# A change to a kernel

A Trainium2 kernel in raw Bass. Each change is traced through the code before it is run; then its result is given, and at the end why.

## The inputs

The reference program's inputs, by name, type and shape:

~~~text
x: float32 [2, 2048, 512]
ctx_768: float32 [2, 128, 384]
g_xattn: float32 [2]
g_ffn: float32 [2]
L0_xattn_Wq: float32 [512, 512]
L0_xattn_bq: float32 [512]
L0_xattn_Wkv: float32 [1024, 384]
L0_xattn_bkv: float32 [1024]
L0_xattn_Wo: float32 [512, 512]
L0_xattn_bo: float32 [512]
L0_ffn_w_router: float32 [512]
L0_ffn_W_qkv: float32 [1536, 512]
L0_ffn_W_out: float32 [512, 512]
L0_ffn_g1: float32 [512]
L0_ffn_g2: float32 [512]
L0_ffn_W1: float32 [1365, 512]
L0_ffn_W2: float32 [1365, 512]
L0_ffn_W3: float32 [512, 1365]
L1_xattn_Wq: float32 [512, 1024]
L1_xattn_Wk: float32 [384, 1024]
L1_xattn_Wv: float32 [384, 1024]
L1_xattn_Wo: float32 [1024, 512]
L1_xattn_bo: float32 [512]
L1_ffn_w1: float32 [2048, 512]
L1_ffn_conv_w: float32 [2048, 1, 3]
L1_ffn_conv_b: float32 [2048]
L1_ffn_w2: float32 [512, 2048]
~~~

## The kernel

This version passes the check below. Parts that the changes do not touch are left out, as marked.

~~~python
from contextlib import ExitStack, contextmanager
import numpy as np
import concourse.bass as bass
from concourse import mybir
ALU = mybir.AluOpType
# ... lines 6 to 11 stand in the diff
P = 128
NB = 2
S = 2048
D = 512
KD = D // P
CTX = 128
DC = 384
KC = DC // P
H = 16
TILE = 512
SUB = TILE // P
LAPS = S // TILE
STEPS = NB * LAPS
HG = 4
GROUPS = H // HG
CAP = 256
HALVES = CAP // P
# ... lines 29 to 39 left out
def stage_semaphores(nc, prefix):
    handles = []
    def sem(name):
        handles.append(nc.alloc_semaphore(name=prefix + name))
        return handles[-1]
    yield sem
    nc.clear_and_free_semaphores(handles)
    nc.all_engine_barrier()
def need(eng, sem, value):
    if not (isinstance(value, int) and value <= 0):
        eng.wait_ge(sem, value)
# ... lines 51 to 66 left out
def is_last(lap, par, n):
    return isinstance(lap, int) and 2 * lap + par >= STEPS - n
def tile_view(x):
    return x.rearrange("(b n c p) d -> b n p c d", b=NB, c=SUB, p=P)
def constants(nc, ctx, io):
    c = {}
    def sb(name, shape, dt):
        c[name] = ctx.enter_context(nc.sbuf_tensor(name, shape, dt))
# ... lines 75 to 80 stand in the diff
    tanhs = ctx.enter_context(nc.semaphore("gates_tanh"))
    with nc.Block() as block:
        @block.sync
        def _(sp):
            for n, name in enumerate(("g_xattn", "g_ffn")):
                sp.dma_start(graw[:, 2 * n:2 * n + 2],
                             io[name].rearrange("(a n) -> a n", a=1).to_broadcast([P, 2])).then_inc(loaded, 16)
        @block.gpsimd
        def _(pool):
            pool.memset(ident[:, :], 0.0).then_inc(made, 1)
            pool.memset(identb[:, :], 0.0).then_inc(made, 1)
# ... lines 92 to 115 stand in the diff
            @block.sync
            def _(sp):
                rows = lambda x: x.rearrange("(k p) n -> p k n", p=P)
                sp.dma_start(cT[:, :, :], rows(io["ctxT"])).then_inc(loaded, 16)
                sp.dma_start(wk[:, :, :], rows(io[L["wk"]])).then_inc(loaded, 16)
                sp.dma_start(wv[:, :, :], rows(io[L["wv"]])).then_inc(loaded, 16)
                if L["bias"]:
                    sp.dma_start(bk[:, :], io["bk0"]).then_inc(loaded, 16)
                    sp.dma_start(bv[:, :], io["bv0"].rearrange("(a n) -> a n", a=1).to_broadcast([P, inner]))\
                      .then_inc(loaded, 16)
            @block.tensor
            def _(pe):
                pe.wait_ge(loaded, 16 * n_loads)
                for n, (kind, a, h) in enumerate(jobs):
                    need(pe, kept, n - 3)
                    for k in range(KC):
                        if kind == "k":
                            mm = pe.matmul(ps[n % 4][:, 0:NB * CTX], wk[:, k, a * P:(a + 1) * P], cT[:, k, :],
                                           start=k == 0, stop=k == KC - 1)
                        else:
                            mm = pe.matmul(ps[n % 4][:, :], cT[:, k, a * CTX:(a + 1) * CTX],
                                           wv[:, k, h * TILE:(h + 1) * TILE], start=k == 0, stop=k == KC - 1)
                    mm.then_inc(made, 1)
            @block.vector
            def _(dve):
                for n, (kind, a, h) in enumerate(jobs):
                    dve.wait_ge(made, n + 1)
                    if kind == "k":
                        out, src = kT[:, a, :, :], ps[n % 4][:, 0:NB * CTX].rearrange("p (b c) -> p b c", b=NB)
                        if L["bias"]:
                            dve.tensor_scalar(out, src, bk[:, a:a + 1], None, ALU.add).then_inc(kept, 1)
                        else:
                            dve.tensor_copy(out, src).then_inc(kept, 1)
                    else:
                        out = V[:, a, h * TILE:(h + 1) * TILE]
                        if L["bias"]:
                            dve.tensor_tensor(out, ps[n % 4][:, :], bv[:, h * TILE:(h + 1) * TILE], ALU.add)\
# ... lines 153 to 158 stand in the diff
    QG = QT // GROUPS
    HT = P // dh
    name = L["name"]
    scale = float(dh) ** -0.5
# ... lines 163 to 184 stand in the diff
            N2 = [sb(f"xn2_{i}", [P, SUB, D]) for i in range(2)]
            rt = [sb(f"router{i}", [P, SUB]) for i in range(2)]
            junk = sb("junk", [P, D])
            tgf = cst["gates"][:, 2:3]
        else:
            N2 = [sb(f"xq_{i}", [P, SUB, D], BF16) for i in range(2)]
            N8 = sb("xq8", [P, SUB, D], I8)
            xn = sb("xn2", [P, SUB, D])
            am = sb("amax", [P, SUB])
            ra = sb("ramax", [P, SUB])
            rt = [sb(f"rs{i}", [P, SUB]) for i in range(2)]
            zb, zf, zeroed, edges = sb("zero_row", [1, D], BF16), sb("zero", [1, 1]), sem("zeroed"), sem("edges")
        st2, mv2 = sb("stats2", [P, SUB, BN]), sb("mv2", [P, SUB, 2])
        var2, rstd2 = sb("var2", [P, SUB]), sb("rstd2", [P, SUB])
        SC = ctx.enter_context(nc.psum_tensor(name + "SC", [P, HG, TILE], F32))
        PJ = ctx.enter_context(nc.psum_tensor(name + "PJ", [P, TILE], F32))
# ... lines 201 to 207 stand in the diff
        stored = [sem(f"stored{i}") for i in range(2)]
# ... lines 209 to 226 stand in the diff
            rows = lambda x: x.rearrange("(k p) n -> p k n", p=P)
            def load_x(lap, par):
                sp.dma_start(X[par][:, :, :], x_dr[par, lap]).then_inc(x_in[par], 16)
            for par in range(2):
                sp.sem_inc(stored[par], 48)
            load_x(0, 0)
            sp.dma_start(wq[:, :, :], rows(io[L["wq"]])).then_inc(w_in, 16)
            if L["bias"]:
                sp.dma_start(bq[:, :], io["bq0"]).then_inc(w_in, 16)
            load_x(0, 1)
            sp.dma_start(wo[:, :, :], rows(io[L["wo"]])).then_inc(b_in, 16)
            sp.dma_start(bo[:, :], io[L["bo"]].rearrange("(a n) -> a n", a=1).to_broadcast([P, D])).then_inc(b_in, 16)
            if post == "route":
                sp.dma_start(wr[:, :], io["w_router"].rearrange("(a n) -> a n", a=1).to_broadcast([P, D]))\
                  .then_inc(b_in, 16)
            if post == "quantise":
# ... lines 243 to 247 left out
                sp.wait_ge(edges, 16 * 4 * NB)
# ... lines 249 to 262 left out
            def step(lap, par):
                n = 2 * lap + par
                if not is_last(lap, par, 3):
# ... lines 266 to 268 left out
                sp.dma_start(R[par][:, :, :], x_dr[par, lap]).then_inc(r_in[par], 16)
                if not (isinstance(lap, int) and n == 0):
                    store(lap - 1 + par, par ^ 1)
            run_steps(sp, step, 2)
            store(LAPS - 1, 1)
            for par in range(2):
# ... lines 275 to 281 stand in the diff
            pool.wait_ge(b_in, 48 if post == "route" else 32)
            pool.tensor_scalar(bo[:, :], bo[:, :], tg, None, ALU.mult).then_inc(bo_ok, 1)
            def ln_rstd(n):
                pool.wait_ge(ln_var, n + 1)
                pool.tensor_tensor(rstd[:, :], var[:, :], cst["minus_half"][:, :], ALU.pow).then_inc(ln_rs, 1)
            def post_rstd(n, c):
                pool.wait_ge(p_var, SUB * n + c + 1)
                pool.tensor_tensor(rstd2[:, c:c + 1], var2[:, c:c + 1], cst["minus_half"][:, 0:1], ALU.pow)\
# ... lines 290 to 293 left out
            def step(lap, par):
# ... lines 295 to 298 left out
                for c in range(SUB):
                    if not first:
                        post_rstd(n - 1, c)
                    if c < 2:
                        if c == 0:
                            pool.wait_ge(r_in[par], 16 * (lap + 1))
                        for i in (2 * c, 2 * c + 1):
                            pool.tensor_tensor(R[par][:, i, :], R[par][:, i, :], bo[:, :], ALU.add)\
# ... lines 307 to 311 left out
        def _(act):
            act.wait_ge(b_in, 48 if post == "route" else 32)
            for k in range(QT):
                act.activation(wo[:, k, :], wo[:, k, :], ACT.Copy, scale=tg).then_inc(wo_ok, 1)
            def keep_xT(n, par, c):
                act.wait_ge(x_tr, SUB * n + c + 1)
                act.activation(xT[par][:, :, c * P:(c + 1) * P], TX[:, :, :], ACT.Copy).then_inc(x_te, 1)
# ... lines 319 to 327 stand in the diff
                keep_q(0, m)
            for c in range(SUB):
                keep_xT(1, 1, c)
            def step(lap, par):
                n = 2 * lap + par
                for j in range(GROUPS):
                    if j >= 2 and not is_last(lap, par, 2):
                        keep_xT(n + 2, par, 2 * (j - 2))
                    for g in range(HG):
                        act.wait_ge(s_mm, H * n + HG * j + g + 1)
                        act.activation(pr[:, g, :], SC[:, g, :], ACT.Exp, scale=scale).then_inc(s_ex, 1)
                    if not is_last(lap, par, 1):
                        for t in range(QG):
                            keep_q(n + 1, QG * j + t)
# ... lines 342 to 345 left out
        def _(pe):
# ... lines 347 to 353 left out
            def project_q(n, par, m):
                pe.wait_ge(x_te, SUB * (n + 1))
                need(pe, q_ev, QT * n + m)
                for k in range(KD):
                    mm = pe.matmul(PJ[:, :], wq[:, k, m * P:(m + 1) * P], xT[par][:, k, :],
                                   start=k == 0, stop=k == KD - 1)
                mm.then_inc(q_mm, 1)
            def project_out(n, par, c):
                pe.wait_ge(o_ok, QT * (n + 1))
                for k in range(QT):
                    mm = pe.matmul(PJ[:, :], oT[par][:, k, c * P:(c + 1) * P], wo[:, k, :],
                                   start=k == 0, stop=k == QT - 1)
# ... lines 366 to 368 left out
            pe.wait_ge(w_in, 32 if L["bias"] else 16)
            for m in range(QT):
                project_q(0, 0, m)
            for c in range(SUB):
                transpose_x(1, 1, c)
            def step(lap, par):
                n = 2 * lap + par
                first = isinstance(lap, int) and n == 0
                last = is_last(lap, par, 1)
                for j in range(GROUPS):
# ... lines 379 to 388 stand in the diff
                            pe.wait_ge(wo_ok, QT)
                        if not last or j == 0:
                            pe.wait_ge(q_ev, QT * (n + 1) + QG * j)
# ... lines 392 to 429 stand in the diff
                project_out(STEPS - 1, 1, c)
        @block.vector
        def _(dve):
            def ln_stats(n, lap, par):
                dve.wait_ge(x_in[par], 16 * (lap + 1))
# ... lines 435 to 440 left out
                dve.tensor_scalar(var[:, :], mv[:, :, 1], LN_EPS, None, ALU.add).then_inc(ln_var, 1)
            def ln_apply(n, par):
                dve.wait_ge(ln_rs, n + 1)
                for c in range(SUB):
                    dve.tensor_scalar(X[par][:, c, :], X[par][:, c, :], mv[:, c, 0:1], rstd[:, c:c + 1],
                                      ALU.subtract, ALU.mult).then_inc(ln_x, 1)
            def add_out(n, lap, par, c):
                dve.wait_ge(w_mm, SUB * n + c + 1)
                dve.wait_ge(biased, SUB * n + c + 1)
                dve.tensor_tensor(R[par][:, c, :], PJ[:, :], R[par][:, c, :], ALU.add).then_inc(fin, 1)
# ... lines 451 to 455 left out
                dve.tensor_scalar(var2[:, c:c + 1], mv2[:, c, 1:2], LN_EPS, None, ALU.add).then_inc(p_var, 1)
            def route(n, lap, par, c):
# ... lines 458 to 461 left out
                dve.tensor_scalar(N2[par][:, c, :], R[par][:, c, :], mv2[:, c, 0:1], rstd2[:, c:c + 1],
                                  ALU.subtract, ALU.mult).then_inc(p_xn, 1)
# ... lines 464 to 466 left out
                dve.scalar_tensor_tensor(out=R[par][:, c, :], in0=N2[par][:, c, :], scalar=tgf, in1=R[par][:, c, :],
                                         op0=ALU.mult, op1=ALU.add).then_inc(p_done, 1)
            def quantise(n, lap, par, c):
# ... lines 470 to 473 left out
                dve.tensor_scalar(xn[:, c, :], R[par][:, c, :], mv2[:, c, 0:1], rstd2[:, c:c + 1],
                                  ALU.subtract, ALU.mult).then_inc(p_xn, 1)
# ... lines 476 to 480 left out
                   .then_inc(p_ra, 1)
                dve.wait_ge(p_ra, 2 * k - 1)
                dve.reciprocal(ra[:, c:c + 1], rt[par][:, c:c + 1]).then_inc(p_ra, 1)
                dve.wait_ge(p_ra, 2 * k)
                dve.tensor_scalar(N8[:, c, :], xn[:, c, :], ra[:, c:c + 1], None, ALU.mult).then_inc(p_i8, 1)
# ... lines 486 to 496 stand in the diff
                ahead = not is_last(lap, par, 2)
# ... lines 498 to 529 stand in the diff
            run_steps(dve, step, 2)
            for c in range(SUB):
                add_out(STEPS - 1, LAPS - 1, 1, c)
                finish(STEPS - 1, LAPS - 1, 1, c)
LAYER0 = dict(name="A_", dh=32, inner=512, bias=True, gate=0, wk="WkT0", wv="WvT0", wq="WqT0", wo="WoT0", bo="bo0",
              x="x", out="x1_d", post="route")
LAYER1 = dict(name="D_", dh=64, inner=1024, bias=False, gate=1, wk="Wk1", wv="Wv1", wq="Wq1", wo="Wo1", bo="bo1",
              x="x1_d", out="x3_d", post="quantise")
def layout(a):
    a = {k: np.asarray(v) for k, v in a.items()}
    c = np.ascontiguousarray
    kv = a["L0_xattn_Wkv"].reshape(H, 2, 32, DC)
    bkv = a["L0_xattn_bkv"].reshape(H, 2, 32)
    return {
        "x": c(a["x"].reshape(NB * S, D)), "ctxT": c(a["ctx_768"].reshape(NB * CTX, DC).T),
        "g_xattn": a["g_xattn"], "g_ffn": a["g_ffn"],
        "WqT0": c(a["L0_xattn_Wq"].T), "bq0": c(a["L0_xattn_bq"].reshape(KD, P).T), "WoT0": c(a["L0_xattn_Wo"].T), "bo0": a["L0_xattn_bo"],
        "WkT0": c(kv[:, 0].reshape(D, DC).T), "WvT0": c(kv[:, 1].reshape(D, DC).T),
        "bk0": c(bkv[:, 0].reshape(KD, P).T), "bv0": c(bkv[:, 1].reshape(D)),
# ... lines 549 to 555 stand in the diff
    }
def choose_tokens(nc, io, cst, idx, xs, base, prefetch):
    NC = S // P
    with stage_semaphores(nc, "B_") as sem, ExitStack() as ctx:
        sb = lambda n, s, d=F32: ctx.enter_context(nc.sbuf_tensor("B_" + n, s, d))
        s_row, s_rc = sb("s_row", [P, NB, S]), sb("s_rc", [NB * NC, P])
        s_col, parts, rank = sb("s_col", [P, NB * NC]), sb("parts", [P, NB * NC, 3]), sb("rank", [P, NB * NC])
        junk, junk2 = sb("junk", [P, S], BF16), sb("junk2", [P, P], BF16)
        before, places = sb("before", [P, P]), sb("places", [P, CAP])
        tokf, tok = sb("tokf", [P, NB * NC, 2]), sb("tok", [P, NB * NC, 2], BF16)
        hot = sb("hot", [P, NC, CAP], BF16)
        idf, idg = sb("idf", [P, NB * HALVES, 2]), sb("idg", [P, NB * HALVES])
        tps = ctx.enter_context(nc.psum_tensor("B_tps", [P, NB * NC], F32))
        ips = ctx.enter_context(nc.psum_tensor("B_ips", [P, NB * HALVES, 2], F32))
        loaded, rows, turned, cols = sem("consts"), sem("rows"), sem("turned"), sem("cols")
        zeroed, counted, ranked, hots = sem("zeroed"), sem("counted"), sem("ranked"), sem("hots")
        found, conv, ready, got = sem("found"), sem("conv"), sem("idx_ready"), sem("gathered")
        with nc.Block() as block:
            @block.sync
            def _(sp):
                sp.dma_start(s_rc[:, :], io["scores_d"].rearrange("(c p) -> c p", p=P)).then_inc(rows, 16)
                for b in range(NB):
                    sp.dma_start(s_row[:, b, :], io["scores_d"][b * S:(b + 1) * S].rearrange("(a n) -> a n", a=1)
                                 .to_broadcast([P, S])).then_inc(rows, 16)
                sp.dma_start(before[:, :], io["c_before"]).then_inc(loaded, 16)
                sp.dma_start(places[:, :], io["c_places"].to_broadcast([P, CAP])).then_inc(loaded, 16)
                sp.dma_start(tokf[:, :, :], io["c_tok"]).then_inc(loaded, 16)
                prefetch(sp)
            @block.tensor
            def _(pe):
                pe.wait_ge(rows, 16 * (1 + NB))
                pe.transpose(tps[:, :], s_rc[:, :], cst["ident"][0:NB * NC, 0:NB * NC]).then_inc(turned, 1)
                for b in range(NB):
                    pe.wait_ge(hots, NC * (b + 1))
                    for h in range(HALVES):
                        for c in range(NC):
                            mm = pe.matmul(ips[:, b * HALVES + h, :], hot[:, c, h * P:(h + 1) * P],
                                           tok[:, b * NC + c, :], start=c == 0, stop=c == NC - 1)
                    mm.then_inc(found, 1)
            @block.vector
            def _(dve):
                dve.memset(parts[:, :, :], 0.0).then_inc(zeroed, 1)
                dve.wait_ge(turned, 1)
                dve.tensor_copy(s_col[:, :], tps[:, :]).then_inc(cols, 1)
                dve.wait_ge(loaded, 48)
# ... lines 601 to 603 left out
                for b in range(NB):
                    for c in range(NC):
# ... lines 606 to 613 left out
                        dve.scalar_tensor_tensor(out=junk2[:, :], in0=s_row[:, b, c * P:(c + 1) * P], scalar=own,
                                                 in1=before[:, :], op0=ALU.is_equal, op1=ALU.mult,
                                                 accum_out=parts[:, n, 2:3]).then_inc(counted, 1)
# ... lines 617 to 625 left out
                dve.wait_ge(found, NB)
                dve.tensor_copy(idf[:, :, :], ips[:, :, :]).then_inc(conv, 1)
                dve.wait_ge(conv, 1)
                dve.scalar_tensor_tensor(out=idg[:, :], in0=idf[:, :, 0], scalar=float(P), in1=idf[:, :, 1],
                                         op0=ALU.mult, op1=ALU.add).then_inc(conv, 1)
# ... lines 631 to 633 left out
            def _(pool):
                pool.wait_ge(ready, 1)
                for n in range(NB * HALVES):
                    for out, src in ((xs, "xn2_d"), (base, "x1_d")):
                        pool.indirect_dma_start(out[:, n, :], None, io[src], bass.IndirectOffsetOnAxis(
                            ap=idx[:, n:n + 1], axis=0)).then_inc(got, 16)
                pool.wait_ge(got, 16 * 2 * NB * HALVES)
def choice_layer(nc, io, cst):
    NS = NB * HALVES
    HD = D // H
    QT = D // P
    scale = float(HD) ** -0.5
    tgf = cst["gates"][:, 2:3]
    with stage_semaphores(nc, "C_") as sem, ExitStack() as ctx:
        sb = lambda n, s, d=F32: ctx.enter_context(nc.sbuf_tensor("C_" + n, s, d))
        idx = sb("idx", [P, NS], mybir.dt.uint32)
        xs, base = sb("xs", [P, NS, D]), sb("base", [P, NS, D])
# ... lines 651 to 655 left out
        def prefetch(sp):
            rows = lambda x: x.rearrange("(k p) n -> p k n", p=P)
            for n, g in enumerate(("g1", "g2")):
                sp.dma_start(gf[:, n, :], io[g].rearrange("(a n) -> a n", a=1).to_broadcast([P, D])).then_inc(w_in, 16)
            sp.dma_start(maskf[:, :, :], io["c_masks"]).then_inc(w_in, 16)
            sp.dma_start(wqkv[:, :, :], rows(io["WqkvT"])).then_inc(w_in, 16)
            sp.dma_start(wout[:, :, :], rows(io["WoutT"])).then_inc(w_in, 16)
            sp.dma_start(w1[:, :, :], rows(io["W1T"])).then_inc(w_in, 16)
            sp.dma_start(w2[:, :, :], rows(io["W2T"])).then_inc(w_in, 16)
# ... lines 665 to 668 left out
        qT, kT, V = wide[:, 0:QT, :], wide[:, QT:2 * QT, :], wide[:, 2 * QT:3 * QT, :]
        gT = wide
        ss, rs = sb("ss", [P, NS]), sb("rs", [P, NS])
        PS = ctx.enter_context(nc.psum_tensor("C_PS", [P, 8, TILE], F32))
        w3_in = sem("w3_in")
        def norm_dve(dve, x, g, tag, stat, ve, sc, out):
# ... lines 675 to 678 left out
            dve.tensor_scalar(ss[:, :], ss[:, :], 1.0 / D, RMS_EPS, ALU.mult, ALU.add).then_inc(ve, 1)
# ... lines 680 to 683 left out
        def norm_pool(pool, ve, sc):
            pool.wait_ge(ve, 1)
            pool.tensor_tensor(rs[:, :], ss[:, :], cst["minus_half"][:, 0:NS], ALU.pow).then_inc(sc, 1)
# ... lines 687 to 692 left out
        stat, ve, sc, out, turned, kept = (sem("1" + n) for n in ("stat", "var", "rstd", "normed", "turned", "hT"))
        made, ev = sem("qkv_made"), sem("qkv_kept")
        with nc.Block() as block:
            @block.sync
            def _(sp):
                full = (MF - 1) * P
                sp.dma_start(w3[:, 0:MF - 1, :], io["W3T"][0:full, :].rearrange("(k p) n -> p k n", p=P))\
                  .then_inc(w3_in, 16)
                sp.dma_start(w3[0:DFF - full, MF - 1, :], io["W3T"][full:DFF, :]).then_inc(w3_in, 16)
            @block.vector
            def _(dve):
                dve.wait_ge(w_in, 16 * 7)
                norm_dve(dve, xs, 0, "1", stat, ve, sc, out)
                dve.tensor_copy(mask[:, :, :], maskf[:, :, :]).then_inc(ve, 1)
            @block.gpsimd
            def _(pool):
                norm_pool(pool, ve, sc)
            @block.tensor
            def _(pe):
                pe.wait_ge(w_in, 16 * 7)
                transpose_pe(pe, out, turned)
                for n in range(3 * QT):
                    pe.wait_ge(kept, KD)
# ... lines 716 to 725 left out
                    mm.then_inc(made, 1)
            @block.scalar
            def _(act):
                for k in range(KD):
                    act.wait_ge(turned, k + 1)
                    act.activation(hT[:, k, :], PS[:, k, :], ACT.Copy).then_inc(kept, 1)
                for n in range(3 * QT):
                    act.wait_ge(made, n + 1)
                    act.activation(wide[:, n, :], PS[:, n % 8, :], ACT.Copy).then_inc(ev, 1)
        units = [(b, j) for b in range(NB) for j in range(QT)]
        W = CAP + P
        with ExitStack() as c2:
            sb2 = lambda n, s, d=F32: c2.enter_context(nc.sbuf_tensor("C_" + n, s, d))
            oT = hT
            mx, m2 = sb2("mx", [P, HALVES, HG]), sb2("m2", [P, HALVES, P], BF16)
            mT, pr, rz = sb2("mT", [P, CAP], BF16), sb2("pr", [P, HG, W]), sb2("rz", [P, CAP])
            names = ("m_scores", "m_max", "m_hi", "m_lo", "m_turned", "mT_ready", "s_made", "probs", "pv", "rz", "oT",
                     "m2_zeroed")
            m_mm, m_mx, m_hi, m_lo, m_tr, m_te, s_mm, s_ex, pv, z_r, o_ok, m2z = (sem("2" + n) for n in names)
            mps = PS[:, 6, 0:CAP // 2].bitcast(BF16)
            up, lo = mask[:, 0, :], mask[:, 1, :]
            with nc.Block() as block:
                @block.tensor
                def _(pe):
                    identb = cst["identb"]
                    rows = lambda g: slice(g * HD, (g + 1) * HD)
                    for n, (b, j) in enumerate(units):
                        q = qT[:, j, b * CAP:(b + 1) * CAP]
                        k = kT[:, j, b * CAP:(b + 1) * CAP]
                        if n:
                            pe.wait_ge(s_ex, HG * n)
# ... lines 757 to 766 left out
                        pe.wait_ge(m_lo, n + 1)
                        if n:
                            pe.wait_ge(m_te, n)
# ... lines 770 to 772 left out
                        pe.wait_ge(m_te, n + 1)
                        for g in range(HG):
# ... lines 775 to 781 left out
                            pe.matmul(PS[:, g, CAP:W], identb[:, :], lo, start=False, stop=True).then_inc(s_mm, 1)
                        pe.wait_ge(s_ex, HG * (n + 1))
                        if n:
                            pe.wait_ge(o_ok, n)
# ... lines 786 to 791 left out
                        mm.then_inc(pv, 1)
                @block.scalar
                def _(act):
                    for n in range(len(units)):
                        for g in range(HG):
                            act.wait_ge(s_mm, HG * n + g + 1)
                            if n:
                                act.wait_ge(pv, n)
                            act.activation(pr[:, g, :], PS[:, g, 0:W], ACT.Exp, scale=scale).then_inc(s_ex, 1)
# ... lines 801 to 822 left out
        made, added, based = sem("o_made"), sem("o_added"), sem("o_based")
        stat, ve, sc, out, turned, kept = (sem("3" + n) for n in ("stat", "var", "rstd", "normed", "turned", "hT"))
        with nc.Block() as block:
            @block.tensor
            def _(pe):
                for n in range(NS):
                    for k in range(KD):
                        mm = pe.matmul(PS[:, 4 + n, :], hT[:, k, n * P:(n + 1) * P], wout[:, k, :],
                                       start=k == 0, stop=k == KD - 1)
                    mm.then_inc(made, 1)
                transpose_pe(pe, out, turned)
            @block.vector
            def _(dve):
                for n in range(NS):
                    dve.wait_ge(made, n + 1)
                    dve.tensor_tensor(xs[:, n, :], PS[:, 4 + n, :], xs[:, n, :], ALU.add).then_inc(added, 1)
                    dve.scalar_tensor_tensor(out=base[:, n, :], in0=PS[:, 4 + n, :], scalar=tgf, in1=base[:, n, :],
                                             op0=ALU.mult, op1=ALU.add).then_inc(based, 1)
                dve.wait_ge(added, NS)
                norm_dve(dve, xs, 1, "3", stat, ve, sc, out)
            @block.gpsimd
            def _(pool):
                norm_pool(pool, ve, sc)
            @block.scalar
            def _(act):
                for k in range(KD):
                    act.wait_ge(turned, k + 1)
                    act.activation(hT[:, k, :], PS[:, k, :], ACT.Copy).then_inc(kept, 1)
# ... lines 851 to 875 left out
                def _(act):
                    for m in range(MF):
                        w = min(P, DFF - m * P)
                        act.wait_ge(made1, m + 1)
                        if m >= 2:
                            act.wait_ge(gated, m - 1)
                        act.activation(sg[0:w, m % 2, :], PS[0:w, m % 2, :], ACT.Silu).then_inc(silu, 1)
                @block.vector
                def _(dve):
                    for m in range(MF):
                        w = min(P, DFF - m * P)
                        dve.wait_ge(silu, m + 1)
                        dve.wait_ge(made2, m + 1)
                        dve.tensor_tensor(gT[0:w, m, :], PS[0:w, 2 + m % 2, :], sg[0:w, m % 2, :], ALU.mult)\
                           .then_inc(gated, 1)
                    for n in range(NS):
                        dve.wait_ge(made3, n + 1)
                        dve.scalar_tensor_tensor(out=base[:, n, :], in0=PS[:, 4 + n, :], scalar=tgf, in1=base[:, n, :],
                                                 op0=ALU.mult, op1=ALU.add).then_inc(summed, 1)
                @block.gpsimd
                def _(pool):
                    for n in range(NS):
                        pool.wait_ge(summed, n + 1)
                        pool.indirect_dma_start(io["x1_d"], bass.IndirectOffsetOnAxis(ap=idx[:, n:n + 1], axis=0),
                                                base[:, n, :], None).then_inc(put, 16)
                    pool.wait_ge(put, 16 * NS)
# ... lines 902 to 912 left out
def ternary_layer(nc, io, cst):
    MEAN = {"w1": DH2 * D, "w2": DH2 * D}
    tg = cst["gates"][:, 3:4]
    with stage_semaphores(nc, "E_") as sem, ExitStack() as ctx:
        sb = lambda n, s, d=F32: ctx.enter_context(nc.sbuf_tensor("E_" + n, s, d))
        w1q, w2q = sb("w1q", [P, KD, DH2], BF16), sb("w2q", [P, MC, D], BF16)
        cw, cb, mean = sb("cw", [P, MC, 3]), sb("cb", [P, MC]), sb("mean", [P, 2])
        with ExitStack() as c1:
# ... lines 921 to 923 left out
            loaded = [sem(f"w_loaded{i}") for i in range(2)]
# ... lines 925 to 928 left out
                def _(sp):
                    sp.dma_start(wf[0][:, :].rearrange("p (k n) -> p k n", k=KD),
                                 io["w1T"].rearrange("(k p) n -> p k n", p=P)).then_inc(loaded[0], 16)
                    sp.dma_start(wf[1][:, :].rearrange("p (k n) -> p k n", k=MC),
                                 io["w2T"].rearrange("(k p) n -> p k n", p=P)).then_inc(loaded[1], 16)
                    sp.dma_start(cw[:, :, :], io["conv_w"]).then_inc(small, 16)
                    sp.dma_start(cb[:, :], io["conv_b"]).then_inc(small, 16)
                @block.tensor
                def _(pe):
                    for i in range(2):
                        pe.wait_ge(summed, i + 1)
                        pe.matmul(sps[:, i, 0:1], cst["ones"][:, :], tot[:, i:i + 1], start=True, stop=True)\
                          .then_inc(spread, 1)
# ... lines 942 to 984 left out
        sp_mm, q8, qb, o_mm, o_ok = sem("ru_spread"), sem("y_int8"), sem("y_bf16"), sem("out_made"), sem("out_added")
# ... lines 986 to 993 left out
        block = ctx.enter_context(nc.Block())
# ... lines 995 to 1025 left out
        def _(pe):
            identb, ident = cst["identb"], cst["ident"]
# ... lines 1028 to 1090 left out
        def _(pool):
            def step(lap, par):
                n = 2 * lap + par
                pool.wait_ge(hh_ok, n + 1)
                for m in range(MC):
                    need(pool, t2, MC * n + m - NBUF + 1)
                    pool.tensor_tensor(hs[m % NBUF][:, 0:TILE + 2:TILE + 1], hh[:, m, :], cst["ones"][:, 0:2],
                                       ALU.mult).then_inc(h_halo, 1)
            run_steps(pool, step, 1, front=2)
        @block.scalar
        def _(act):
# ... lines 1102 to 1114 left out
            def step(lap, par):
                n = 2 * lap + par
                first = isinstance(lap, int) and n == 0
                for m in range(MC + 1):
                    if m < MC:
                        act.wait_ge(h_s, MC * n + m + 1)
                        need(act, sil, MC * n + m - NBUF + 1)
                        act.activation(cv[m % NBUF][:, :], hs[m % NBUF][:, 1:TILE + 1], ACT.Identity,
                                       bias=cb[:, m:m + 1], scale=cw[:, m, 1:2]).then_inc(cen, 1)
# ... lines 1124 to 1210 left out
def program(nc, io):
    with ExitStack() as ctx:
        cst = constants(nc, ctx, io)
# ... lines 1214 to 1221 left out
    arrays, io = {}, {}
# ... lines 1223 to 1225 left out
        io[name] = nc.dram_tensor(f"in_{name}", a.shape, mybir.dt.from_np(a.dtype), kind="ExternalInput").ap()
    for name, shape, dt in (("x1_d", [NB * S, D], F32), ("xn2_d", [NB * S, D], F32), ("scores_d", [NB * S], F32),
                            ("x3_d", [NB * S, D], F32), ("xq_d", [NB, S + 2, D], BF16), ("rs_d", [NB, S + 2], F32)):
        io[name] = nc.dram_tensor(name, shape, dt, kind="Internal").ap()
# ... lines 1230 to 1233 left out
~~~

## The check

Each version is built for the chip and then run in the instruction-level simulator with its race detector on. The run must end, and the outputs must be finite and agree with the reference within bounds. A version can fail by a data race, a semaphore race, a deadlock, NaN or inf, wrong values, a read of memory that it has not written, or a refusal by the build. The simulator fills memory that was never written with NaN and refuses most reads of bytes that still belong to an earlier tile.

## Change 1, to the kernel above

~~~diff
--- before.py
+++ after.py
@@ -6,6 +6,7 @@
 ACT = mybir.ActivationFunctionType
 AX = mybir.AxisListType
 F32 = mybir.dt.float32
+F32R = mybir.dt.float32r
 BF16 = mybir.dt.bfloat16
 I8 = mybir.dt.int8
 I32 = mybir.dt.int32
@@ -75,6 +76,7 @@
         return c[name]
     ident, identb = sb("ident", [P, P], F32), sb("identb", [P, P], BF16)
     ones, minus = sb("ones", [P, P], F32), sb("minus", [P, P], BF16)
+    pick = sb("pick", [P, HG, P], BF16)
     half = sb("minus_half", [P, SUB], F32)
     graw, gates = sb("gates_raw", [P, 4], F32), sb("gates", [P, 4], F32)
     made, loaded = ctx.enter_context(nc.semaphore("const_made")), ctx.enter_context(nc.semaphore("gates_loaded"))
@@ -92,24 +94,35 @@
             pool.memset(ones[:, :], 1.0).then_inc(made, 1)
             pool.memset(minus[:, :], -1.0).then_inc(made, 1)
             pool.memset(half[:, :], -0.5).then_inc(made, 1)
-            pool.wait_ge(made, 5)
+            pool.memset(pick[:, :, :], -1.0).then_inc(made, 1)
+            pool.wait_ge(made, 6)
             for m in (ident, identb):
                 pool.affine_select(out=m[:, :], in_=m[:, :], compare_op=ALU.not_equal, fill=1.0, base=0,
                                    pattern=[[-1, P]], channel_multiplier=1).then_inc(made, 1)
+            pool.affine_select(out=pick[:, :, :], in_=pick[:, :, :], compare_op=ALU.is_ge, fill=0.0, base=0,
+                               pattern=[[-P // HG, HG], [0, P]], channel_multiplier=1).then_inc(made, 1)
+            pool.wait_ge(made, 9)
+            pool.affine_select(out=pick[:, :, :], in_=pick[:, :, :], compare_op=ALU.is_ge, fill=0.0, base=1,
+                               pattern=[[P // HG, HG], [0, P]], channel_multiplier=-1).then_inc(made, 1)
         @block.scalar
         def _(act):
             act.wait_ge(loaded, 32)
             act.activation(gates[:, :], graw[:, :], ACT.Tanh).then_inc(tanhs, 1)
     return c
-def context_stage(nc, io, L, kT, V):
+def context_stage(nc, io, sem, L, kh, kl, V):
     inner, MT = L["inner"], L["inner"] // P
     NV = inner // TILE
-    with stage_semaphores(nc, L["name"]) as sem, ExitStack() as ctx:
+    with ExitStack() as ctx:
         sb = lambda n, s, d=F32: ctx.enter_context(nc.sbuf_tensor(L["name"] + n, s, d))
         cT, wk, wv = sb("ctxT", [P, KC, NB * CTX]), sb("wk", [P, KC, inner]), sb("wv", [P, KC, inner])
         bk, bv = sb("bk", [P, MT]), sb("bv", [P, inner])
+        kT = sb("kT", [P, MT, NB, CTX])
         ps = [ctx.enter_context(nc.psum_tensor(L["name"] + f"kv_ps{n}", [P, TILE], F32)) for n in range(4)]
-        loaded, made, kept = sem("kv_loaded"), sem("kv_made"), sem("kv_kept")
+        loaded, made, kept, high, low = (sem("kv_" + n) for n in ("loaded", "made", "kept", "high", "low"))
+        padded = L["dh"] < P // 2
+        places = [(slice(r * L["dh"], (r + 1) * L["dh"]), r) for r in range(P // L["dh"])] if padded \
+            else [(slice(0, P), 0)]
+        n_zero = 2 if padded else 0
         jobs = [("k", m, 0) for m in range(MT)] + [("v", b, n) for b in range(NB) for n in range(NV)]
         n_loads = 5 if L["bias"] else 3
         with nc.Block() as block:
@@ -153,6 +166,21 @@
                                .then_inc(kept, 1)
                         else:
                             dve.tensor_copy(out, ps[n % 4][:, :]).then_inc(kept, 1)
+                for i, (rows, r) in enumerate(places):
+                    dve.wait_ge(high, n_zero + i + 1)
+                    dve.tensor_tensor(kl[rows, :, :, r, :], kT[rows, :, :, :], kh[rows, :, :, r, :].bitcast(F32),
+                                      ALU.subtract).then_inc(low, 1)
+            @block.gpsimd
+            def _(pool):
+                if padded:
+                    pool.memset(kh[:, :, :, :, :].bitcast(F32), 0.0).then_inc(high, 1)
+                    pool.memset(kl[:, :, :, :, :].bitcast(F32), 0.0).then_inc(high, 1)
+            @block.scalar
+            def _(act):
+                act.wait_ge(kept, MT)
+                need(act, high, n_zero)
+                for rows, r in places:
+                    act.activation(kh[rows, :, :, r, :], kT[rows, :, :, :], ACT.Copy).then_inc(high, 1)
 def attention(nc, io, cst, L):
     dh, inner = L["dh"], L["inner"]
     QT = inner // P
@@ -163,22 +191,24 @@
     tg = cst["gates"][:, L["gate"]:L["gate"] + 1]
     with stage_semaphores(nc, name) as sem, ExitStack() as ctx:
         sb = lambda n, s, d=F32: ctx.enter_context(nc.sbuf_tensor(name + n, s, d))
-        kT, V = sb("kT", [P, QT, NB, CTX]), sb("V", [P, NB, inner])
-        context_stage(nc, io, L, kT, V)
+        KZ = HT if dh < P // 2 else 1
+        kh, kl = (sb(n, [P, QT, NB, KZ, CTX], F32R) for n in ("k_high", "k_low"))
+        V = sb("V", [P, NB, inner])
+        context_stage(nc, io, sem, L, kh, kl, V)
         wq, wo = sb("wq", [P, KD, inner]), sb("wo", [P, QT, D])
         bq, bo = sb("bq", [P, QT]), sb("bo", [P, D])
         X = [sb(f"x{i}", [P, SUB, D]) for i in range(2)]
         R = [sb(f"res{i}", [P, SUB, D]) for i in range(2)]
         xT = [sb(f"xT{i}", [P, KD, TILE]) for i in range(2)]
-        qT = sb("qT", [P, QT, TILE])
+        qh, ql = sb("q_high", [P, QT, TILE], F32R), sb("q_low", [P, QT, TILE], F32R)
         oT = [sb(f"oT{i}", [P, QT, TILE]) for i in range(2)]
         pr = sb("probs", [P, HG, TILE])
         rz = sb("rz", [P, TILE])
         stats, mv = sb("stats", [P, SUB, BN]), sb("mv", [P, SUB, 2])
         var, rstd = sb("var", [P, SUB]), sb("rstd", [P, SUB])
-        mx = sb("mx", [P, HG, SUB])
-        m2 = sb("m2", [P, QG, SUB, P], BF16)
-        mT = sb("mT", [P, QG, TILE], BF16)
+        mx = sb("mx", [P, SUB, HG])
+        m2 = sb("m2", [P, SUB, P], BF16)
+        mT = sb("mT", [P, TILE], BF16)
         post = L["post"]
         if post == "route":
             wr = sb("w_router", [P, D])
@@ -201,7 +231,7 @@
         TX = ctx.enter_context(nc.psum_tensor(name + "TX", [P, KD, P], F32))
         OB = ctx.enter_context(nc.psum_tensor(name + "OB", [P, TILE], F32))
         ZB = ctx.enter_context(nc.psum_tensor(name + "ZB", [P, TILE], F32))
-        mps = ZB[:, 0:QG * TILE // 2].bitcast(BF16).rearrange("p (t n) -> p t n", t=QG)
+        mps = ZB[:, 0:TILE // 2].bitcast(BF16)
         w_in, b_in = sem("w_in"), sem("b_in")
         sp_passed, dve_passed = sem("sp_passed"), sem("dve_passed")
         x_in, r_in = [sem(f"x_in{i}") for i in range(2)], [sem(f"r_in{i}") for i in range(2)]
@@ -209,18 +239,20 @@
         wo_ok, bo_ok, m2z = sem("wo_scaled"), sem("bo_scaled"), sem("m2_zeroed")
         ln_st, ln_mv, ln_var, ln_rs, ln_x = (sem(n) for n in ("ln_stats", "ln_mv", "ln_var", "ln_rstd", "ln_x"))
         x_tr, x_te = sem("x_transposed"), sem("xT_ready")
-        q_mm, q_ev = sem("q_made"), sem("q_ready")
+        q_mm, q_hi, q_ev = sem("q_made"), sem("q_high"), sem("q_ready")
         m_mm, m_mx, m_hi, m_lo, m_tr, m_te = (sem(n) for n in (
             "m_scores", "m_max", "m_hi", "m_lo", "m_transposed", "mT_ready"))
         s_mm, s_ex = sem("s_made"), sem("probs_ready")
-        pv, z_r, o_ok = sem("pv_made"), sem("rz_ready"), sem("oT_ready")
+        z_mm, pv, z_r, o_ok = sem("z_made"), sem("pv_made"), sem("rz_ready"), sem("oT_ready")
         w_mm, fin, biased = sem("out_made"), sem("x_added"), sem("res_biased")
         p_st, p_mv, p_var, p_rs, p_xn, p_done = (sem(n) for n in (
             "post_stats", "post_mv", "post_var", "post_rstd", "post_xn", "post_done"))
         p_am, p_ra, p_i8, p_bf = (sem(n) for n in ("post_amax", "post_ramax", "post_int8", "post_bf16"))
         x_dr, out_dr = tile_view(io[L["x"]]), tile_view(io[L["out"]])
-        def heads_of(j, t):
-            return [(t * HT + r, slice(r * dh, (r + 1) * dh), slice(r * dh, r * dh + 2)) for r in range(HT)]
+        def heads_of(t):
+            return [(t * HT + r, slice(0, P) if KZ > 1 else slice(r * dh, (r + 1) * dh), r if KZ > 1 else 0)
+                    for r in range(HT)]
+        PV = P // HG
         block = ctx.enter_context(nc.Block())
         @block.sync
         def _(sp):
@@ -275,7 +307,7 @@
                 sp.wait_ge(stored[par], 48 * (LAPS + 1))
         @block.gpsimd
         def _(pool):
-            pool.memset(m2[:, :, :, :], 0.0).then_inc(m2z, 1)
+            pool.memset(m2[:, :, :], 0.0).then_inc(m2z, 1)
             if post == "quantise":
                 pool.memset(zb[:, :], 0.0).then_inc(zeroed, 1)
                 pool.memset(zf[:, :], 0.0).then_inc(zeroed, 1)
@@ -319,9 +351,9 @@
             def keep_q(n, m):
                 act.wait_ge(q_mm, QT * n + m + 1)
                 if L["bias"]:
-                    act.activation(qT[:, m, :], PJ[:, :], ACT.Identity, bias=bq[:, m:m + 1]).then_inc(q_ev, 1)
+                    act.activation(qh[:, m, :], PJ[:, :], ACT.Identity, bias=bq[:, m:m + 1]).then_inc(q_hi, 1)
                 else:
-                    act.activation(qT[:, m, :], PJ[:, :], ACT.Copy).then_inc(q_ev, 1)
+                    act.activation(qh[:, m, :], PJ[:, :], ACT.Copy).then_inc(q_hi, 1)
             for c in range(SUB):
                 keep_xT(0, 0, c)
             for m in range(QT):
@@ -379,10 +411,17 @@
                     pe.wait_ge(q_ev, QT * n + QG * (j + 1))
                     need(pe, s_ex, H * n + HG * j)
                     for t in range(QG):
+                        i = QG * j + t
                         for c in range(SUB):
-                            for g, f, _ in heads_of(j, t):
-                                mm = pe.matmul(SC[:, g, c * P:(c + 1) * P], qT[f, QG * j + t, c * P:(c + 1) * P],
-                                               kT[f, QG * j + t, par, :], start=True, stop=True)
+                            toks = slice(c * P, (c + 1) * P)
+                            if KZ > 1:
+                                mm = pe.matmul(SC[:, c, :], qh[:, i, toks],
+                                               kh[:, i, par, :, :].rearrange("p h x -> p (h x)"),
+                                               start=True, stop=True)
+                            else:
+                                for g, f, _ in heads_of(t):
+                                    mm = pe.matmul(SC[:, c, g * CTX:(g + 1) * CTX], qh[f, i, toks],
+                                                   kh[f, i, par, 0, :], start=True, stop=True)
                     mm.then_inc(m_mm, 1)
                     if not first:
                         if j == 0:
@@ -392,38 +431,41 @@
                         else:
                             pe.wait_ge(fin, SUB * (n - 1) + j)
                         project_out(n - 1, par ^ 1, j)
-                    pe.wait_ge(m_lo, QG * (GROUPS * n + j + 1))
+                    pe.wait_ge(m_lo, GROUPS * n + j + 1)
                     need(pe, o_ok, QT * n + QG * j)
-                    for t in range(QG):
-                        for c in range(SUB):
-                            mm = pe.transpose(mps[:, t, c * P:(c + 1) * P], m2[:, t, c, :], cst["identb"][:, :])
+                    for c in range(SUB):
+                        mm = pe.transpose(mps[:, c * P:(c + 1) * P], m2[:, c, :], cst["identb"][:, :])
                     mm.then_inc(m_tr, 1)
                     if j >= 2 and not is_last(lap, par, 2):
                         transpose_x(n + 2, par, 2 * (j - 2))
                     pe.wait_ge(m_te, GROUPS * n + j + 1)
                     for t in range(QG):
-                        for g, f, _ in heads_of(j, t):
-                            pe.matmul(SC[:, g, :], kT[f, QG * j + t, par, :], qT[f, QG * j + t, :],
-                                      start=True, stop=False)
-                        for g, _, f in heads_of(j, t):
-                            pe.matmul(SC[:, g, :], cst["minus"][f, :], mT[f, t, :], start=False, stop=True)\
+                        i = QG * j + t
+                        for g, f, z in heads_of(t):
+                            for k, q, start in ((kh, qh, True), (kl, qh, False), (kh, ql, False)):
+                                pe.matmul(SC[:, g, :], k[f, i, par, z, :], q[f, i, :], start=start, stop=False)
+                            pe.matmul(SC[:, g, :], cst["pick"][:, g, :], mT[:, :], start=False, stop=True)\
                               .then_inc(s_mm, 1)
                     if not last:
                         if not first:
                             pe.wait_ge(fin, SUB * (n - 1) + j + 1)
-                        for t in range(QG):
-                            project_q(n + 1, par ^ 1, QG * j + t)
+                        project_q(n + 1, par ^ 1, QG * j)
                     if j >= 2 and not is_last(lap, par, 2):
                         transpose_x(n + 2, par, 2 * (j - 2) + 1)
+                    pe.wait_ge(s_ex, H * n + HG * (j + 1))
+                    for g in range(HG):
+                        mm = pe.matmul(ZB[g * PV:(g + 1) * PV, :], cst["ones"][:, 0:PV], pr[:, g, :],
+                                       start=True, stop=True)
+                    mm.then_inc(z_mm, 1)
                     for t in range(QG):
-                        pe.wait_ge(s_ex, H * n + HG * j + HT * (t + 1))
                         need(pe, o_ok, QT * n + QG * j + t)
-                        for g, f, _ in heads_of(j, t):
-                            h = HG * j + g
-                            pe.matmul(OB[f, :], V[:, par, h * dh:(h + 1) * dh], pr[:, g, :], start=True, stop=True)
-                        for g, f, _ in heads_of(j, t):
-                            mm = pe.matmul(ZB[f, :], cst["ones"][:, 0:dh], pr[:, g, :], start=True, stop=True)
+                        for g in range(HG):
+                            v = (HG * j + g) * dh + t * PV
+                            mm = pe.matmul(OB[g * PV:(g + 1) * PV, :], V[:, par, v:v + PV], pr[:, g, :],
+                                           start=True, stop=True)
                         mm.then_inc(pv, 1)
+                        if t == 0 and QG > 1 and not last:
+                            project_q(n + 1, par ^ 1, QG * j + 1)
             run_steps(pe, step, 2)
             for c in range(SUB):
                 pe.wait_ge(fin, SUB * (STEPS - 2) + SUB if c == 0 else SUB * (STEPS - 1) + c)
@@ -486,11 +528,22 @@
                 dve.wait_ge(p_i8, k)
                 dve.tensor_copy(N2[par][:, c, :], N8[:, c, :]).then_inc(p_done, 1)
             finish = route if post == "route" else quantise
+            def keep_q_low(n, m):
+                dve.wait_ge(q_hi, QT * n + m + 1)
+                if L["bias"]:
+                    dve.scalar_tensor_tensor(out=ql[:, m, :], in0=PJ[:, :], scalar=bq[:, m:m + 1],
+                                             in1=qh[:, m, :].bitcast(F32), op0=ALU.add, op1=ALU.subtract)\
+                       .then_inc(q_ev, 1)
+                else:
+                    dve.tensor_tensor(ql[:, m, :], PJ[:, :], qh[:, m, :].bitcast(F32), ALU.subtract)\
+                       .then_inc(q_ev, 1)
             ln_stats(0, 0, 0)
             ln_apply(0, 0)
             ln_stats(1, 0, 1)
             ln_apply(1, 1)
             dve.wait_ge(m2z, 1)
+            for m in range(QT):
+                keep_q_low(0, m)
             def step(lap, par):
                 n = 2 * lap + par
                 first = isinstance(lap, int) and n == 0
@@ -498,32 +551,34 @@
                 for j in range(GROUPS):
                     k = GROUPS * n + j + 1
                     dve.wait_ge(m_mm, k)
-                    dve.tensor_reduce(mx[:, :, :], SC[:, :, :].rearrange("p g (c x) -> p g c x", x=CTX),
+                    dve.tensor_reduce(mx[:, :, :], SC[:, :, :].rearrange("p c (g x) -> p c g x", x=CTX),
                                       AX.X, ALU.max).then_inc(m_mx, 1)
                     dve.wait_ge(m_mx, k)
                     need(dve, m_tr, k - 1)
-                    parts = [(mx[:, t * HT:(t + 1) * HT, :].rearrange("p r c -> p c r"),
-                              m2[:, t, :, :].rearrange("p c (r x) -> p c r x", r=HT)) for t in range(QG)]
-                    for m, d in parts:
-                        dve.tensor_copy(d[:, :, :, 0], m).then_inc(m_hi, 1)
-                    dve.wait_ge(m_hi, QG * k)
-                    for m, d in parts:
-                        dve.tensor_tensor(d[:, :, :, 1], m, d[:, :, :, 0], ALU.subtract).then_inc(m_lo, 1)
+                    m = m2[:, :, :].rearrange("p c (g x) -> p c g x", g=HG)
+                    dve.tensor_copy(m[:, :, :, 0], mx[:, :, :]).then_inc(m_hi, 1)
+                    dve.wait_ge(m_hi, k)
+                    dve.tensor_tensor(m[:, :, :, 1], mx[:, :, :], m[:, :, :, 0], ALU.subtract).then_inc(m_lo, 1)
                     if not first and j:
                         finish(n - 1, lap - 1 + par, par ^ 1, j - 1)
                     dve.wait_ge(m_tr, k)
-                    dve.tensor_copy(mT[:, :, :], mps).then_inc(m_te, 1)
+                    dve.tensor_copy(mT[:, :], mps).then_inc(m_te, 1)
                     if not first:
                         add_out(n - 1, lap - 1 + par, par ^ 1, j)
                     if ahead and j == 0:
                         ln_stats(n + 2, lap + 1, par)
                     if ahead and j == 1:
                         ln_apply(n + 2, par)
+                    last = is_last(lap, par, 1)
+                    if not last:
+                        keep_q_low(n + 1, QG * j)
+                    dve.wait_ge(z_mm, k)
+                    dve.reciprocal(rz[:, :], ZB[:, :]).then_inc(z_r, 1)
+                    dve.wait_ge(z_r, k)
                     for t in range(QG):
-                        i = QT * n + QG * j + t + 1
-                        dve.wait_ge(pv, i)
-                        dve.reciprocal(rz[:, :], ZB[:, :]).then_inc(z_r, 1)
-                        dve.wait_ge(z_r, i)
+                        if t and not last:
+                            keep_q_low(n + 1, QG * j + t)
+                        dve.wait_ge(pv, QT * n + QG * j + t + 1)
                         dve.tensor_tensor(oT[par][:, QG * j + t, :], OB[:, :], rz[:, :], ALU.mult).then_inc(o_ok, 1)
                 if not first:
                     finish(n - 1, lap - 1 + par, par ^ 1, SUB - 1)
@@ -549,7 +604,7 @@
         "w_router": a["L0_ffn_w_router"], "WqkvT": c(a["L0_ffn_W_qkv"].T), "WoutT": c(a["L0_ffn_W_out"].T),
         "g1": a["L0_ffn_g1"], "g2": a["L0_ffn_g2"], "W1T": c(a["L0_ffn_W1"].T), "W2T": c(a["L0_ffn_W2"].T),
         "W3T": c(a["L0_ffn_W3"].T),
-        "Wq1": a["L1_xattn_Wq"], "Wk1": a["L1_xattn_Wk"], "Wv1": a["L1_xattn_Wv"], "Wo1": a["L1_xattn_Wo"],
+        "Wq1": a["L1_xattn_Wq"], "Wk1": a["L1_xattn_Wk"], "Wv1": a["L1_xattn_Wv"], "Wo1": c(a["L1_xattn_Wo"].reshape(GROUPS, HG, 2, 32, D).transpose(0, 2, 1, 3, 4).reshape(H * 64, D)),
         "bo1": a["L1_xattn_bo"],
         "w1T": c(a["L1_ffn_w1"].T), "w2T": c(a["L1_ffn_w2"].T), "conv_w": c(a["L1_ffn_conv_w"].reshape(MC, P, 3).transpose(1, 0, 2)),
         "conv_b": c(a["L1_ffn_conv_b"].reshape(MC, P).T),
~~~

### Trace

1. Hunks in order.
- `F32R` named.
- New constant `pick` [128, 4, 128] BF16: one memset, two `affine_select`, counted on `made`.
- `context_stage` takes the caller's `sem`, makes `kT` local, adds `high` and `low`, and fills `kh`, `kl` (F32R) from Pool, ACT and DVE.
- `attention`: `kh`/`kl` [P, QT, NB, KZ, CTX], `qh`/`ql` F32R, smaller `mx`, `m2`, `mT`, `mps`; new `q_hi`, `z_mm`; new `heads_of(t)`, `PV` = 32.
- `keep_q` writes `qh` and increments `q_hi`.
- PE: max pass laid out as `SC[:, c, (g x)]`, three-term score pass plus the `pick` matmul, ZB/OB by 32-partition slices, second `project_q` moved.
- DVE: `keep_q_low` increments `q_ev`; reciprocal once per group.
- `Wo1` rows permuted.

2. `made` on Pool. Six memsets give 6, met by `wait_ge(made, 6)`. Two identity selects and the first `pick` select give 9, met by `wait_ge(made, 9)`. The in-place rewrite is ordered.

3. Values of `pick`. The select rule comes from the identity: expression p − i, `not_equal`, `fill=1.0` yields a diagonal, so the input is kept where the comparison holds and filled elsewhere.
- First select: `-P // HG` = −32, so p − 32g ≥ 0 keeps −1 for p ≥ 32g.
- Second select: `base=1`, `channel_multiplier=-1`, step +32, so 1 − p + 32g ≥ 0 keeps p ≤ 32g + 1.
- The result is −1 on rows 32g and 32g+1. `m` views `m2` as `(g x)` with x = 32, hi at x=0 and lo at x=1, which become rows 32g and 32g+1 of `mT`. Other rows come from the zero memset behind `m2z`. The rows match.

4. `context_stage` counts. Layer 0: dh = 32 < 64, padded, four places, `n_zero` = 2. ACT waits `kept` ≥ MT = 4 (the k jobs come first) and `high` ≥ 2, then adds four, giving 3 to 6. DVE waits 3, 4, 5, 6. Only ACT increments after 2, so each value has one meaning. Layer 1: one place, `n_zero` = 0, DVE waits 1. DVE's write of `kl` follows `high` ≥ 3, hence both memsets. `low` is never waited on, and the removed `stage_semaphores` carried `all_engine_barrier()`. Order toward the next block rests on the end of `nc.Block()`, whose code is not printed. `choice_layer` chains blocks over `hT` with no semaphore between them, which shows such an end orders.

5. Who writes the F32R matmul operands, and as what type? `qh`, `ql` and `kl[rows…]` are written under F32R by ACT and DVE. The padding of `kh` and `kl` is written by `pool.memset(kh[...].bitcast(F32), 0.0)`, an F32 write later consumed as float32r by `pe.matmul(SC[:, c, :], qh[:, i, toks], kh[:, i, par, :, :]…)`. The Trainium skill ("DMA: Bandwidth & Descriptors") treats float32r as a type that a destination is cast into. Whether a build refuses an F32-typed producer for a float32r matmul, the Trainium skill does not say. This stays open as a build risk.

6. Tile positions. Layer 1 max pass: `f` = 0:64 and 64:128, both written to `SC[:, c, g*CTX…]`, one bank c. For t=0: g=0 from rows 0:64 into columns 0:128, then g=1 from rows 64:128 into columns 128:256, back to back with no wait. Before the change each head had its own bank `SC[:, g, …]`. The Trainium skill ("PSUM — Partial Sum Buffer") states that two TensorE writes from different row tiles into one bank and quadrant collide and that software must separate them. Both outputs cover partitions 0–127 of bank c, with 128 columns each. Nothing sits between the two `pe.matmul` calls in `for g, f, _ in heads_of(t)`. This is a PSUM bank conflict in layer 1, first at n=0, j=0, t=0, c=0. Layer 0 uses `KZ > 1`, one full-array matmul per bank, and is free of it.

7. Layer 1 score pass. Per g: three matmuls on rows `f` into bank g, then `pick[:, g, :]` on all 128 rows into the same bank, then g+1 into another bank. The passing code kept `minus[f]` at the same start row as `f`. Now a 64-row tile is followed at once by a full-array matmul in one bank; the cited collision concerns row tiles of one tiling mode, so this is the weaker case. Accumulation is one group per bank, opened by `start=True`.

8. ZB sharing. `mps` (1 KiB) lies in ZB. The transposes wait `o_ok` ≥ QT·n + QG·j, which follows the previous reciprocal through `z_r`. The Z matmuls follow `pe.wait_ge(m_te, …)`, so the `mT` copy has finished. ZB and OB slices start at 0, 32, 64, 96: column tiles on disjoint quadrants, allowed to share a bank. OB rewrite for t=1 waits `o_ok`. `rz` is rewritten after `z_mm` k+1, which follows the transposes that waited on `o_ok`.

9. PJ has a new reader. ACT reads PJ after `q_mm`; DVE reads it after `q_hi`, so the two never overlap. `project_q` needs `q_ev` ≥ QT·n + m, now DVE's increment. Layer 1, n=0, j=0: `project_q(1, ·, 0)` needs 8 (prologue), `project_q(1, ·, 1)` needs 9, given by `keep_q_low(1, 0)`, which precedes DVE's `z_mm` wait. `project_out` at j waits `q_ev` ≥ QT(n+1) + QG·j; the j == 0 branch is partly left out. The moved `project_q` follows one that waited `fin`.

10. Cycles and overwrite of `qh`. ACT runs the four exps, then `keep_q(n+1, QG·j)`; DVE's `keep_q_low` waits on it; PE's Z needs only `s_ex`. For t=1, PE issues `project_q`, ACT copies, DVE subtracts, then multiplies after `pv`; PE's OB(t=1) needs `o_ok` of t=0, issued earlier. Prologue: DVE does both LN passes before `keep_q_low(0, m)`, and `transpose_x(1, 1, c)` follows the projections. No cycle appears. `qh[:, m]` is overwritten after `s_mm` of that group, when its matmul readers have completed.

11. Layouts. Layer 0: v = (4j+g)·32, oT row g·32+d, natural order. Layer 1: tile (j, t) row g·32+d holds head 4j+g, dim 32t+d; `Wo1` reshaped (j, g, t, d) and transposed to (j, t, g, d) agrees. `rz` quadrant g matches head g.

12. SBUF per partition, KiB, layer 1: kh+kl 16, V 8, wq 16, wo 16, bo 2, X 16, R 16, xT 16, qh+ql 32, oT 32, pr 8, rz 2, m2+mT 2, N2 8, N8 2, xn 8, zb 1, sum 201; constants about 2.5; statistics under 1. Near 204.5 against about 208. In bytes: 205,824 + 2,608 + about 600 = 209,032 against about 212,800. It fits. Layer 0: 32+4+16+2+48+16+16+8+2+2+20 = 166.

13. Weighing. Semaphores, layouts and space close. The fault with a stated rule is step 6: two row tiles writing bank `SC[:, c]` unseparated, on every schedule in layer 1. The float32r producer of step 5 would be met earlier, at the build, but rests on behaviour not printed. The forecast is a PSUM bank conflict.

Verdict before the run: it fails with a data race (chance of passing: 38 in 100).

### Result

The version failed with a data race.

~~~text
PsumBankConflict: PSUM bank conflict (core 0): PE WRITE(D_SC) and the earlier PE WRITE(D_SC) both use PSUM bank 0, partitions 0-31, and nothing orders them: the earlier instruction is PE instruction #2284 and engine PE is only synchronized with PE instructions through #2279. PSUM collision: two Tensor Engine matmuls from different row tiles (stationary operands at SBUF partitions 0 and 64, tiling mode 64x128) write the same PSUM bank quadrant (partitions 0-127 and 0-127) without ordering. The PE array runs different row tiles of one tiling mode concurrently; on trn2 this is NRT error 1004 (PSUM_COLLISION) at 4 or more fp32 columns per matmul and silently wrong sums at 1-2 columns.
Prior Instruction I-5936 :  PE Matmult wait:S[D_q_ready]>=2 out=[dt.float32@D_SC_set:[[2048, 128], [1, 128]]] in=[dt.float32r@D_k_high_set:[[2048, 64], [1, 128]], dt.float32r@D_q_high_set:[[4096, 64], [1, 128]]] start_tensor_calc=True stop_tensor_calc=True tile_size=(64, 128) tile_position=(0, 0) 
Current Instruction I-5937 :  PE Matmult out=[dt.float32@D_SC_set+128:[[2048, 128], [1, 128]]] in=[dt.float32r@D_k_high_set+131072:[[2048, 64], [1, 128]], dt.float32r@D_q_high_set+262144:[[4096, 64], [1, 128]]] start_tensor_calc=True stop_tensor_calc=True tile_size=(64, 128) tile_position=(64, 0) 
~~~

## Trying a fix

Step 6 found it. I-5936 (rows 0, `D_SC`) and I-5937 (rows 64, `D_SC+128`) are its g=0 and g=1, both in bank 0. Padding costs 16 KiB, which step 12 lacks; one bank per head separates the row tiles.

~~~diff
--- before.py
+++ after.py
@@ -421,5 +421,5 @@
                             else:
                                 for g, f, _ in heads_of(t):
-                                    mm = pe.matmul(SC[:, c, g * CTX:(g + 1) * CTX], qh[f, i, toks],
+                                    mm = pe.matmul(SC[:, g, toks], qh[f, i, toks],
                                                    kh[f, i, par, 0, :], start=True, stop=True)
                     mm.then_inc(m_mm, 1)
@@ -552,5 +552,6 @@
                     k = GROUPS * n + j + 1
                     dve.wait_ge(m_mm, k)
-                    dve.tensor_reduce(mx[:, :, :], SC[:, :, :].rearrange("p c (g x) -> p c g x", x=CTX),
+                    peak = mx[:, :, :] if KZ > 1 else mx[:, :, :].rearrange("p c g -> p g c")
+                    dve.tensor_reduce(peak, SC[:, :, :].rearrange("p b (s x) -> p b s x", x=CTX),
                                       AX.X, ALU.max).then_inc(m_mx, 1)
                     dve.wait_ge(m_mx, k)
~~~

Each layer 1 bank g now receives only row tile 0 or only row tile 64 in the max pass, and the permuted `peak` view puts every maximum at its place in `mx`. Counts and space stay equal. Risks are the strided reduce output, the 64-row tile followed by the full-array `pick` matmul in one bank, and layer 1 code that never ran to its end. The passing kernel also mixed tile heights in one bank, so a pass is likely. Chance of passing: 85 in 100.

The patched version passed the check.

The run confirms that the patch cures the fault. The patched version was not run on a chip. Layer 1 gives up the max pass's `SC[:, c, (g x)]` layout and keeps one bank per head, with the permuted `peak` view filling `mx`; layer 0 keeps the new layout. No order is added, and the printed code shows no other place to mend.

## Why change 1 failed

The deciding rule is in the Trainium skill ("PSUM — Partial Sum Buffer"): different row tiles of one tiling mode may not write one bank and quadrant at the same time, whatever the columns, and software must separate them. Before the change, `SC[:, g, c * P:(c + 1) * P]` gave each head its own bank. A chip would be harmed: the same page reports error 1004 from 4 fp32 columns per matmul, and these write 128.

The trace in hindsight. Step 6 decided it. Two side remarks are false, and neither bears on the fault. Step 1 lists `mx` among the smaller tiles, but [P, HG, SUB] became [P, SUB, HG], the same size with its axes swapped; `m2`, `mT` and `mps` shrink only in layer 1, since `QG` is 1 in layer 0. Step 9 says that the `j == 0` branch is partly left out, but the listing and the diff together print all of it: the branch waits for `wo_ok`, then comes the `q_ev` wait, which only the last step at j > 0 replaces by a wait on `fin`.

Step 5's doubt is settled for this check: the build accepted the F32 memsets of `kh` and `kl`, which the patched version keeps. Step 7's weaker case, 64-row matmuls followed by the full-array `pick` matmul in one bank, also stands in the patched version, and the simulator accepts it. Step 4 inferred the ordering at the end of `nc.Block()` from its use in `choice_layer`; the code of `nc.Block()` is not printed. Step 12's items recount to 201 KiB and 166 KiB, with the statistics size guessed.

To carry over. When a change moves which index of a PSUM tensor selects the bank, list for each matmul the height and start partition of its operands and the bank and quadrants that it writes. Two row tiles of one tiling mode that write the same bank and quadrant with only queue order between them can collide, even on disjoint columns.
